# A change to a kernel

A Trainium2 kernel in raw Bass. Each change is traced through the code before it is run; then its result is given, and at the end why.

## The inputs

From the reference program:

~~~python
kernel_name = 'mk_flamingo_gated_d4_seqx_r8_f85d6c'
~~~

The reference program's inputs, by name, type and shape:

~~~text
x: float32 [128, 64, 128]
ctx_1024: float32 [128, 64, 128]
g_xattn: float32 [4]
g_ffn: float32 [4]
L0_xattn_gamma_x: float32 [128]
L0_xattn_beta_x: float32 [128]
L0_xattn_gamma_l: float32 [128]
L0_xattn_beta_l: float32 [128]
L0_xattn_Wq: float32 [128, 512]
L0_xattn_Wkv: float32 [128, 1024]
L0_xattn_Wo: float32 [512, 128]
L0_ffn_gate_w: float32 [8, 128]
L0_ffn_We: float32 [8, 128, 128]
L1_xattn_ln1_g: float32 [128]
L1_xattn_ln1_b: float32 [128]
L1_xattn_ln2_g: float32 [128]
L1_xattn_ln2_b: float32 [128]
L1_xattn_Wq: float32 [128, 128]
L1_xattn_Wk: float32 [128, 128]
L1_xattn_Wv: float32 [128, 128]
L1_xattn_Wfc: float32 [128, 128]
L1_ffn_W_fc: float32 [512, 128]
L1_ffn_W_proj: float32 [128, 512]
L2_xattn_Wk: float32 [128, 128]
L2_xattn_Wv: float32 [128, 128]
L2_xattn_bv: float32 [128]
L2_xattn_Wq: float32 [128, 128]
L2_xattn_bq: float32 [128]
L2_xattn_Wo: float32 [128, 128]
L2_xattn_bo: float32 [128]
L2_ffn_Wr: float32 [128, 8]
L2_ffn_br: float32 [8]
L2_ffn_W1: float32 [8, 128, 192]
L2_ffn_b1: float32 [8, 192]
L2_ffn_W2: float32 [8, 192, 128]
L2_ffn_b2: float32 [8, 128]
L3_xattn_WQ: float32 [128, 128]
L3_xattn_WK: float32 [128, 128]
L3_xattn_WV: float32 [128, 128]
L3_ffn_w_gate: float32 [384, 128]
L3_ffn_w_up: float32 [384, 128]
L3_ffn_w_down: float32 [128, 384]
~~~

## The kernel

This version passes the check below. Parts that the changes do not touch are left out, as marked.

~~~python
from contextlib import ExitStack
import concourse.bass as bass
from concourse import mybir
ALU = mybir.AluOpType
ACT = mybir.ActivationFunctionType
AX = mybir.AxisListType
F32 = mybir.dt.float32
I16 = mybir.dt.int16
U16 = mybir.dt.uint16
U32 = mybir.dt.uint32
P = 128
SEQ = 64
D = 128
PAIR = P // SEQ
EPS = 1e-5
EXPERTS = 8
GROUP = 4
GCOLS = GROUP * P
DUO = 2
H0, HD0 = 8, 64
INNER = H0 * HD0
HPAIRS = H0 // 2
VW = HD0 + 1
# ... lines 24 to 32 left out
C_IDENT, C_COS, C_SIN, C_IOTA, C_MASK8, C_CAUSAL, C_MHALF, C_HEAD, C_ONES = \
    0, 128, 192, 256, 264, 272, 336, 340, 342
C_END = C_ONES + 128
class Tile:
    def __init__(self, idx, par):
        self.idx, self.par = idx, par
    def has(self, k):
        return not isinstance(self.idx, int) or self.idx >= k
    def back(self, k):
        return Tile(self.idx - k, (self.par - k) % 2)
class Signal:
    def __init__(self, sem, per=1, base=0):
        self.sem, self.per, self.base = sem, per, base
# ... lines 46 to 52 left out
    def at(self, t):
        return self.sems[t.par]
# ... lines 55 to 57 left out
        for sem in self.sems:
            eng.wait_ge(sem, self.base + n // 2 * 16 * self.per)
def steps(eng, n, lead, lag, body):
    def fixed(s):
        body(lambda k: Tile(s + k, (s + k) % 2) if 0 <= s + k < n else None)
    first = (lag + 3) // 2 * 2
    end = first + (n - lead - first) // 2 * 2
    if end - first < 4:
        for s in range(-lead, n + lag):
            fixed(s)
        return
    for s in range(-lead, first):
        fixed(s)
    with eng.Fori(first // 2, end // 2) as i:
        for u in range(2):
            body(lambda k, u=u: Tile(i * 2 + (u + k), (u + k) % 2))
    for s in range(end, n + lag):
        fixed(s)
class Kit:
    def __init__(self, nc, ctx, args, out):
        self.nc, self.ctx, self.a, self.out = nc, ctx, args, out
        self.T = args["x"].shape[0] // PAIR
        self.psum = ctx.enter_context(nc.psum_tensor("banks", [P, 8, 512], F32))
        self.x = self.sb("x_tiles", [P, self.T, D])
        self.konst = self.sb("konst", [P, C_END])
        self.arena = self.sb("arena", [P, 30720])
        self.taken, self.fronts, self.sems, self.counted = 0, {}, {}, {}
        self.ident = self.konst[:, C_IDENT:C_IDENT + P]
        self.st = self.sb("bn_parts", [P, GROUP, 2, 6])
        self.mv = self.sb("mean_var", [P, GROUP, 2, 2])
        self.ve = self.sb("var_eps", [P, GROUP, 2])
        self.rstd = self.sb("rstd", [P, GROUP, 2])
        self.xh = self.sb("xhat", [P, GROUP, D])
# ... lines 91 to 93 left out
        self.ctxT_dram = nc.dram_tensor("ctxT_scratch", [self.T, P, P], F32, kind="Internal").ap()
# ... lines 95 to 97 left out
    def sb(self, name, shape, dt=F32):
        return self.ctx.enter_context(self.nc.sbuf_tensor(name, shape, dt))
    def sem(self, name):
        return self.ctx.enter_context(self.nc.semaphore(name))
# ... lines 102 to 105 left out
    def sig(self, n, name, per=1):
        sem, base = self.shared_sem(name)
        self.counted[name] = base + per * n
        return Signal(sem, per, base)
    def sigs(self, n, names):
        return {name: self.sig(n, name, per) for name, per in names.items()}
    def transfers(self, n, name, per=1):
        (even, base), (odd, _) = (self.shared_sem(name + side) for side in ("_even", "_odd"))
        for side in ("_even", "_odd"):
            self.counted[name + side] = base + n // 2 * 16 * per
        return Transfers(even, odd, base, per)
    def stage_memory(self):
        self.taken = 0
    def take(self, cols):
        a = self.arena[:, self.taken:self.taken + cols]
        self.taken += cols
        assert self.taken <= 30720, self.taken
        return a
# ... lines 124 to 127 left out
    def hold(self, eng):
        eng.sem_inc(self.gate_pass, 1)
def tile_stats(k, f, dve, t, slot):
    dve.bn_stats(k.st[:, slot, 0, :], k.x[:, t.idx, :]).then_inc(f["stats"].sem, 1)
    dve.wait_ge(*f["stats"](t))
    k.hold(dve)
    dve.bn_aggr(k.mv[:, slot, 0, :], k.st[:, slot, 0, :]).then_inc(f["aggr"].sem, 1)
# ... lines 135 to 138 left out
                       EPS * EPS if twice else EPS, ALU.mult, ALU.add).then_inc(f["vareps"].sem, 1)
    pool.wait_ge(*f["vareps"](t))
    pool.tensor_tensor(k.rstd[:, slot, 0:1], k.ve[:, slot, 0:1], k.konst[:, C_MHALF:C_MHALF + 1],
                       ALU.pow).then_inc(f["rstd_ready"].sem, 1)
def tile_xhat(k, f, dve, t, slot, out=None):
    dve.wait_ge(*f["rstd_ready"](t))
    dve.tensor_scalar(k.xh[:, slot, :] if out is None else out, k.x[:, t.idx, :], k.mv[:, slot, 0, 0:1],
                      k.rstd[:, slot, 0:1], ALU.subtract, ALU.mult).then_inc(f["xhat_ready"].sem, 1)
# ... lines 147 to 153 left out
    nc, a, ps = k.nc, k.a, k.psum
# ... lines 155 to 171 left out
    k.A = [sb("A2", [P, D]), sb("A3", [P, D])]
    k.B = [sb("B2", [P, D]), sb("B3", [P, D])]
    k.bqk, k.bout = sb("bqk", [P, 1]), sb("bout", [P, D])
# ... lines 175 to 229 left out
        for dst, src in loads[0::2]:
# ... lines 231 to 237 left out
        for dst, src in loads[1::2]:
# ... lines 239 to 244 left out
        for dst, src in ((k.wfc1[:, :], ps[:, 0, :]), (k.wpr1[:, :, :].rearrange("p c d -> p (c d)"), ps[:, 1, :]),
                         (woT, ps[:, 2, 0:D]), (k.wg0[:, :], ps[:, 2, 2 * D:2 * D + EXPERTS]),
                         (k.b1c[:, :], ps[:, 2, 3 * D:3 * D + CHUNKS2])):
# ... lines 248 to 262 left out
        for dst, src in ((k.wq0, wq_raw), (k.wk0, wk_raw)):
# ... lines 264 to 269 left out
        dve.tensor_reduce(q_max, q_raw, AX.X, ALU.max, apply_absolute_value=True).then_inc(dequant, 1)
# ... lines 271 to 318 left out
    return dict(sync=sync, scalar=scalar, vector=vector, tensor=tensor)
def attention0(k, no):
    nc, ps, T = k.nc, k.psum, k.T
# ... lines 322 to 324 left out
    two = lambda n: [k.take(n) for _ in range(2)]
# ... lines 326 to 332 left out
    V = [v.rearrange("p (b h e) -> p b h e", b=PAIR, e=VW) for v in two(PAIR * H0 * VW)]
    mx = k.take(PAIR * HPAIRS)
    prob = k.take(PAIR * 512).rearrange("p (b n) -> p b n", b=PAIR)
    probT = k.take(PAIR * 512).rearrange("p (b c n) -> p b c n", b=PAIR, c=HPAIRS)
    rec = k.take(H0)
    on = k.take(INNER)
# ... lines 339 to 344 left out
    preset = k.sem("L0_preset")
    ctx_dram = k.a["ctx_1024"].rearrange("(t b) s d -> t (b s) d", b=PAIR)
# ... lines 347 to 350 left out
        def body(at):
            if t := at(3):
                if t.has(2):
                    sp.wait_ge(*f["xT_psum"](t.back(2)))
                sp.dma_start(cin[t.par], ctx_dram[t.idx]).then_inc(ctx_loaded.at(t), 16)
            if t := at(1):
                sp.wait_ge(*s["z_ready"](t))
                sp.dma_start(k.z1T_dram[t.idx], z1o[t.par]).then_inc(k.z1T_stored.at(t), 16)
                sp.wait_ge(*s["ctxT_sb"](t))
                sp.dma_start(k.ctxT_dram[t.idx], cto[t.par]).then_inc(k.ctxT_stored.at(t), 16)
                sp.wait_ge(*s["kc"](t))
                if t.has(1):
                    sp.wait_ge(*s["ksin"](t.back(1)))
                for to, of in ((slice(0, 64), slice(64, P)), (slice(64, P), slice(0, 64))):
                    sp.dma_start(kr[to, :], kc[of, :]).then_inc(swapped.at(t), 16)
        steps(sp, T, 3, 1, body)
    def gpsimd(pool):
# ... lines 368 to 371 left out
        def body(at):
            if t := at(2):
                sl = t.par
                pool.wait_ge(*f["aggr"](t))
                k.hold(pool)
                pool.tensor_scalar(k.ve[:, sl, 0:1], k.mv[:, sl, 0, 1:2], 1.0 + EPS, EPS * EPS, ALU.mult, ALU.add)
                pool.tensor_scalar(k.ve[:, sl, 1:2], k.mv[:, sl, 1, 1:2], 1.0, EPS, ALU.mult, ALU.add)\
                    .then_inc(f["vareps"].sem, 1)
                pool.wait_ge(*f["vareps"](t))
                pool.tensor_tensor(k.rstd[:, sl, :], k.ve[:, sl, :],
                                   k.konst[:, C_MHALF:C_MHALF + 2], ALU.pow).then_inc(f["rstd_ready"].sem, 1)
# ... lines 383 to 395 left out
                    mm.then_inc(s["s_psum"].sem, 1)
# ... lines 397 to 417 left out
                mm.then_inc(s["q_psum"].sem, 1)
# ... lines 419 to 427 left out
                pe.transpose(ps[:, 4, 2 * P:3 * P], cin[t.par], k.ident).then_inc(f["xT_psum"].sem, 1)
# ... lines 429 to 433 left out
                mm.then_inc(s["out_psum"].sem, 1)
# ... lines 435 to 442 left out
                    mm.then_inc(s["pt_psum"].sem, 1)
# ... lines 444 to 452 left out
                    mm.then_inc(s["v_psum"].sem, 1)
# ... lines 454 to 465 left out
    def vector(dve):
        k.ready(dve)
        def body(at):
            if t := at(2):
                sl = t.par
# ... lines 471 to 473 left out
                dve.bn_stats(k.st[:, sl, 0, :], k.x[:, t.idx, :]).then_inc(f["stats"].sem, 1)
# ... lines 475 to 477 left out
                dve.bn_aggr(k.mv[:, sl, 0, :], k.st[:, sl, 0, :]).then_inc(f["aggr"].sem, 1)
# ... lines 479 to 481 left out
                dve.reciprocal(rec.rearrange("p (k h) -> p k h", k=2), heads[:, :, :, HD0]).then_inc(s["recip"].sem, 1)
# ... lines 483 to 491 left out
                    dve.tensor_reduce(m, sc, AX.X, ALU.max).then_inc(s["smax"].sem, 1)
# ... lines 493 to 495 left out
                        .then_inc(s["sshift"].sem, 1)
            if t := at(2):
                sl = t.par
# ... lines 499 to 507 left out
            if t := at(2):
                sl = t.par
# ... lines 510 to 520 left out
                    .then_inc(f["x_updated"].sem, 1)
# ... lines 522 to 542 left out
                    act.activation(prob[:, b], prob[:, b], ACT.Exp, scale=HD0 ** -0.5).then_inc(s["prob"].sem, 1)
# ... lines 544 to 566 left out
                        .then_inc(s["pt_sb"].sem, 1)
# ... lines 568 to 571 left out
                                   ACT.Copy).then_inc(s["v_sb"].sem, 1)
        steps(act, T, 2, 1, body)
    return dict(sync=sync, gpsimd=gpsimd, tensor=tensor, vector=vector, scalar=scalar)
def sub(g, j):
    return Tile(g.idx * GROUP + j, j % 2)
# ... lines 577 to 601 left out
def group_front(k, f, xTg, bank, twice=False):
    def dve_stats(dve, g, j):
        dve.bn_stats(k.st[:, j, 0, :], k.x[:, sub(g, j).idx, :]).then_inc(f["stats"].sem, 1)
# ... lines 605 to 608 left out
            dve.bn_aggr(k.mv[:, j, 0, :], k.st[:, j, 0, :]).then_inc(f["aggr"].sem, 1)
# ... lines 610 to 619 left out
    dve_part.stats, dve_part.aggr, dve_part.xhat = dve_stats, dve_aggr, dve_xhat
# ... lines 621 to 625 left out
                           EPS * EPS if twice else EPS, ALU.mult, ALU.add).then_inc(f["vareps"].sem, GROUP)
        pool.wait_ge(*f["vareps"](last))
        pool.tensor_tensor(k.rstd[:, :, 0], k.ve[:, :, 0], k.konst[:, C_MHALF:C_MHALF + GROUP],
                           ALU.pow).then_inc(f["rstd_ready"].sem, GROUP)
# ... lines 630 to 635 left out
        mm.then_inc(f["xT_psum"].sem, 1)
    def act_part(act, g):
        act.wait_ge(*f["xT_psum"](g))
        act.activation(xTg[g.par], k.psum[:, bank, :], ACT.Copy).then_inc(f["xT_sb"].sem, 1)
# ... lines 640 to 644 left out
class Combine:
# ... lines 646 to 651 left out
    def scalar(self, act, g, j, coef, bank):
        s, t = self.s, sub(g, j)
        act.wait_ge(*s["y_psum"](t))
        if t.has(2):
            act.wait_ge(*s["summed"](t.back(2), 1))
        for i, e in enumerate(self.experts[1]):
            act.activation(self.scaled[t.par][:, i * D:(i + 1) * D], self.k.psum[:, bank, i * D:(i + 1) * D],
                           ACT.Copy, scale=coef[:, j, e:e + 1]).then_inc(s["scaled"].sem, 1)
# ... lines 660 to 671 left out
    def vector(self, dve, g, j, coef, bank):
        s, t = self.s, sub(g, j)
        x, half = self.k.x[:, t.idx, :], self.half[t.par]
        def add(i, into, base):
# ... lines 676 to 689 left out
        dve.tensor_tensor(x, x, half, ALU.add).then_inc(self.f["x_updated"].sem, 1)
def experts0(k, no):
    ps, G = k.psum, k.T // GROUP
# ... lines 693 to 703 left out
    d_front, p_front, t_front, a_front = group_front(k, f, xTg, 0)
    wide = [P, GROUP, EXPERTS]
    def gpsimd(pool):
        def body(at):
            if g := at(2):
                p_front(pool, g)
            if g := at(0):
                for j in range(GROUP):
                    combine.gpsimd(pool, g, j)
# ... lines 713 to 763 left out
        def body(at):
            if g := at(2):
                for j in range(GROUP):
                    d_front.stats(dve, g, j)
                d_front.aggr(dve, g)
            def tile(j):
                if g := at(0):
                    combine.vector(dve, g, j, coef[g.par], 2 + j)
            if g := at(1):
                top_two(g)
            tile(0)
            if g := at(2):
                for j in range(GROUP):
                    d_front.xhat(dve, g, j)
            tile(1)
            if g := at(1):
                coefficients(g)
            tile(2)
            tile(3)
        steps(dve, G, 2, 0, body)
    def scalar(act):
        def body(at):
            for j in range(GROUP):
                if g := at(0):
                    if j == 0:
                        act.wait_ge(*s["coef"](g))
                    combine.scalar(act, g, j, coef[g.par], 6 + j % 2)
                if j == 0 and (g := at(1)):
                    act.wait_ge(*s["gap"](g))
                    act.activation(e, gap, ACT.Exp).then_inc(s["e"].sem, 1)
            if g := at(2):
                a_front(act, g)
        steps(act, G, 2, 0, body)
    return dict(gpsimd=gpsimd, tensor=tensor, vector=vector, scalar=scalar)
def attention1(k, no):
    ps, T = k.psum, k.T
# ... lines 800 to 802 left out
    two = lambda n: [k.take(n) for _ in range(2)]
    HALF = H1 // 2
# ... lines 805 to 810 left out
    mx = k.take(H1).rearrange("p (n h) -> p n h", n=2)
    prob = [v.rearrange("p (n h i) -> p n h i", n=2, h=HALF) for v in two(H1 * SEQ)]
    probT = k.take(H1 * SEQ).rearrange("p (n i) -> p n i", n=2)
    rec = k.take(H1)
    on, oT = k.take(D), k.take(D)
# ... lines 816 to 819 left out
    preset = k.sem("A1_preset")
    def sync(sp):
        def body(at):
            if t := at(3):
                if t.has(2):
                    sp.wait_ge(*s["vq_psum"](t.back(2)))
                for u in range(2):
                    sp.dma_start(zs[t.par][:, :, u, :], k.z1T_dram[t.idx].rearrange("p (b i) -> p b i", b=PAIR))\
                        .then_inc(loads[u].at(t), 16)
# ... lines 829 to 838 left out
        def body(at):
            if t := at(3):
                tile_rstd(k, f, pool, t, t.par, True)
# ... lines 842 to 850 left out
                        .then_inc(s["s_psum"].sem, 1)
            if t := at(-2):
                pe.wait_ge(*s["ot_sb"](t))
                pe.matmul(ps[:, 0, D:2 * D], oT, k.w1a[:, 3, :], start=True, stop=True).then_inc(s["out_psum"].sem, 1)
# ... lines 855 to 904 left out
    def vector(dve):
# ... lines 906 to 914 left out
        def body(at):
# ... lines 916 to 932 left out
            if t := at(-2):
                dve.wait_ge(*s["out_psum"](t))
                dve.scalar_tensor_tensor(out=k.x[:, t.idx, :], in0=ps[:, 0, D:2 * D], scalar=k.gates[:, 1:2],
                                         in1=k.x[:, t.idx, :], op0=ALU.mult, op1=ALU.add)\
                    .then_inc(f["x_updated"].sem, 1)
            if t := at(-1):
                dve.wait_ge(*s["recip"](t))
                dve.tensor_tensor(on.rearrange("p (n e) -> p n e", e=HD1), heads[:, :, 0:HD1],
                                  rec.unsqueeze(2).broadcast_to([P, H1, HD1]), ALU.mult).then_inc(s["onorm"].sem, 1)
            if t := at(2):
                dve.wait_ge(*s["k_psum"](t))
                dve.tensor_tensor(KM[t.par], ps[:, 2, 0:P].rearrange("p (n i) -> p n i", n=2).unsqueeze(2)
                                  .broadcast_to([P, 2, HALF, SEQ]),
                                  k.konst[:, C_MASK8:C_MASK8 + HALF].unsqueeze(1).unsqueeze(3)
                                  .broadcast_to([P, 2, HALF, SEQ]), ALU.mult).then_inc(s["km"].sem, 1)
# ... lines 948 to 950 left out
    def scalar(act):
        act.wait_ge(preset, 8)
        def body(at):
            if t := at(0):
                for n in range(2):
                    act.wait_ge(*s["sshift"](t, n + 1))
                    act.activation(prob[t.par][:, n], prob[t.par][:, n], ACT.Exp, scale=HD1 ** -0.5)\
                        .then_inc(s["prob"].sem, 1)
            if t := at(1):
                act.wait_ge(*s["vq_psum"](t))
                for b in range(PAIR):
                    rows = slice(64 * b, 64 * b + 64)
                    act.activation(QB[t.par][rows, :, b, :], ps[rows, 1, 0:P].rearrange("p (n i) -> p n i", n=2),
                                   ACT.Copy).then_inc(s["qb"].sem, 1)
                for h in range(2):
                    rows = slice(64 * h, 64 * h + 64)
                    act.activation(VB[t.par][rows, :, :, h, 0:HD1],
                                   ps[rows, 1, D:3 * D].rearrange("p (b n h e) -> p b n h e", b=PAIR, h=2,
                                                                  e=HD1)[:, :, :, h],
                                   ACT.Copy).then_inc(s["vb"].sem, 1)
            if t := at(0):
                for n in range(2):
                    act.wait_ge(*s["pt_psum"](t, n + 1))
                    act.activation(probT[:, n], ps[:, 5 + n, :], ACT.Copy).then_inc(s["pt_sb"].sem, 1)
            if t := at(-1):
                act.wait_ge(*s["ot_psum"](t))
                act.activation(oT, ps[:, 0, 0:D], ACT.Copy).then_inc(s["ot_sb"].sem, 1)
            if t := at(2):
                act.wait_ge(*f["xT_psum"](t))
                act.activation(zt[t.par], ps[:, 1, 3 * D:4 * D], ACT.Identity, scale=k.aff[:, 6:7],
                               bias=k.aff[:, 7:8]).then_inc(s["zt"].sem, 1)
# ... lines 982 to 1001 left out
def spiking1(k, no):
# ... lines 1003 to 1008 left out
    sq = [v.rearrange("p (c n) -> p c n", c=NC) for v in (k.take(NC * GCOLS) for _ in range(2))]
    count = [k.take(GCOLS) for _ in range(2)]
    edges = spike_thresholds()
    s = k.sigs(G, dict(h_psum=NC, relu=NC, sq=NC, y_psum=1, count=SPIKE_STEPS))
    d_front, p_front, t_front, a_front = group_front(k, f, xTg, 0)
    Y = 5
    def gpsimd(pool):
        def body(at):
            if g := at(3):
                p_front(pool, g)
        steps(pool, G, 3, 0, body)
    def tensor(pe):
        def body(at):
            if g := at(2):
                t_front(pe, g)
            if g := at(1):
                pe.wait_ge(*f["xT_sb"](g))
                for c in range(NC):
                    if g.has(1):
                        pe.wait_ge(*s["relu"](g.back(1), c + 1))
                    pe.matmul(ps[:, 1 + c, :], k.wfc1[:, c * P:(c + 1) * P], xTg[g.par], start=True, stop=True)\
                        .then_inc(s["h_psum"].sem, 1)
            if g := at(0):
                if g.has(2):
                    pe.wait_ge(*s["count"](g.back(2)))
                for j in range(GROUP):
                    for c in range(NC):
                        if j == 0:
                            pe.wait_ge(*s["sq"](g, c + 1))
                        mm = pe.matmul(ps[:, Y + g.par, j * P:(j + 1) * P], sq[g.par][:, c, j * P:(j + 1) * P],
                                       k.wpr1[:, c, :], start=c == 0, stop=c == NC - 1)
                mm.then_inc(s["y_psum"].sem, 1)
        steps(pe, G, 2, 0, body)
    def vector(dve):
        def fired(g, n):
            y, c = ps[:, Y + g.par, :], count[g.par]
            if n == 0:
                dve.wait_ge(*s["y_psum"](g))
                if g.has(2):
                    dve.wait_ge(*f["x_updated"](sub(g.back(2), GROUP - 1)))
                dve.tensor_scalar(c, y, edges[0], None, ALU.is_gt).then_inc(s["count"].sem, 1)
            else:
                dve.wait_ge(*s["count"](g, n))
                dve.scalar_tensor_tensor(out=c, in0=y, scalar=edges[n], in1=c, op0=ALU.is_gt, op1=ALU.add)\
                    .then_inc(s["count"].sem, 1)
        def update(g):
            dve.wait_ge(*s["count"](g))
            x = k.x[:, bass.ds(g.idx * GROUP, GROUP), :].rearrange("p j n -> p (j n)")
            dve.scalar_tensor_tensor(out=x, in0=count[g.par], scalar=k.spike_gate[:, :], in1=x, op0=ALU.mult,
                                     op1=ALU.add).then_inc(f["x_updated"].sem, GROUP)
        def body(at):
            g, new = at(-1), at(3)
            for n in range(GROUP):
                if new:
                    d_front.stats(dve, new, n)
                if g:
                    fired(g, n)
            if new:
                d_front.aggr(dve, new)
            if g:
                fired(g, SPIKE_STEPS - 1)
            if new:
                for j in range(GROUP):
                    d_front.xhat(dve, new, j)
            if g:
                update(g)
        steps(dve, G, 3, 1, body)
    def scalar(act):
        def body(at):
            if g := at(2):
                a_front(act, g)
            if g := at(1):
                for c in range(NC):
                    act.wait_ge(*s["h_psum"](g, c + 1))
                    if g.has(1):
                        act.wait_ge(*s["sq"](g.back(1), c + 1))
                    act.activation(relu[:, c, :], ps[:, 1 + c, :], ACT.Relu).then_inc(s["relu"].sem, 1)
                for c in range(NC):
                    act.wait_ge(*s["relu"](g, c + 1))
                    if c == 0 and g.has(2):
                        act.wait_ge(*s["y_psum"](g.back(2)))
# ... lines 1090 to 1282 stand in the diff
    ps, G = k.psum, k.T // GROUP
    f = group_signals(k, no)
    k.stage_memory()
    xTg = [k.take(GCOLS) for _ in range(2)]
    hT = [v.rearrange("p (c n) -> p c n", c=CHUNKS2) for v in (k.take(CHUNKS2 * GCOLS) for _ in range(2))]
    small = lambda: k.take(GROUP * EXPERTS).rearrange("p (j e) -> p j e", j=GROUP)
    score, shifted, expd, hits, coef = small(), small(), small(), small(), [small() for _ in range(2)]
    route = Route(k)
    smax, ssum, srec = k.take(GROUP), k.take(GROUP), k.take(GROUP)
    coefT = k.take(GCOLS)
    b2sum = [k.take(GCOLS) for _ in range(2)]
    combine = Combine(k, f, (range(0, EXPERTS, 2), range(1, EXPERTS, 2)), extra=True)
    y_psum = combine.s["y_psum"]
    s = k.sigs(G, dict(
        l_psum=1, score=1, smax=1, shifted=1, expd=1, ssum=1, srec=1, routing_prob=1, hits=1, coef=1, ct_psum=1,
        ct_sb=1, b2_psum=1, b2_sb=1, h_psum=CHUNKS2, h_sb=CHUNKS2))
    d_front, p_front, t_front, a_front = group_front(k, f, xTg, 0)
    wide = [P, GROUP, EXPERTS]
    def gpsimd(pool):
        def body(at):
            if g := at(2):
                p_front(pool, g)
            if g := at(0):
                pool.wait_ge(*s["b2_sb"](g))
                for j in range(GROUP):
                    combine.gpsimd(pool, g, j, b2sum[g.par])
        steps(pool, G, 2, 0, body)
    def tensor(pe):
# ... lines 1311 to 1318 left out
        def outputs(g, j):
            cols = slice(j * P, (j + 1) * P)
            t = sub(g, j)
            if t.has(2):
                pe.wait_ge(*f["x_updated"](t.back(2)))
            def out(e):
                return ps[:, 4 + t.par + 2 * (e % 2), (e // 2) * D:(e // 2 + 1) * D]
            for pair in range(EXPERTS // 2):
                both = (2 * pair, 2 * pair + 1)
                for e in both:
                    pe.matmul(out(e), hT[g.par][:, e, cols], k.w2a[:, e, :], start=True, stop=False)
                for e in both:
                    rows = slice(64 * (e % 2), 64 * (e % 2) + 64)
                    mm = pe.matmul(out(e), hT[g.par][rows, EXPERTS + pair, cols], k.w2b[rows, pair, :],
                                   start=False, stop=True)
            mm.then_inc(y_psum.sem, 1)
        def body(at):
# ... lines 1336 to 1339 left out
            if nxt:
                pe.wait_ge(*f["xT_sb"](nxt))
# ... lines 1342 to 1354 left out
            if nxt:
                hidden(nxt, 8)
                pe.wait_ge(*s["coef"](nxt))
                for j in range(GROUP):
                    mm = pe.transpose(ps[0:EXPERTS, 1, j * P:(j + 1) * P], coef[nxt.par][:, j], k.ident)
# ... lines 1360 to 1371 left out
    def vector(dve):
        def scores(g):
            dve.wait_ge(*s["l_psum"](g))
            dve.tensor_tensor(score, ps[:, 1, 0:GROUP * EXPERTS].rearrange("p (j e) -> p j e", j=GROUP),
                              k.br2[:, :].unsqueeze(1).broadcast_to(wide), ALU.add).then_inc(s["score"].sem, 1)
            dve.wait_ge(*s["score"](g))
            dve.tensor_reduce(smax, score, AX.X, ALU.max).then_inc(s["smax"].sem, 1)
            dve.wait_ge(*s["smax"](g))
            dve.tensor_tensor(shifted, score, smax.unsqueeze(2).broadcast_to(wide), ALU.subtract)\
                .then_inc(s["shifted"].sem, 1)
        def routing(g):
            dve.wait_ge(*s["expd"](g))
            dve.tensor_reduce(ssum, expd, AX.X, ALU.add).then_inc(s["ssum"].sem, 1)
            dve.wait_ge(*s["ssum"](g))
            dve.reciprocal(srec, ssum).then_inc(s["srec"].sem, 1)
# ... lines 1387 to 1393 left out
            dve.tensor_tensor(hits, route.hit[0], route.hit[1], ALU.add).then_inc(s["hits"].sem, 1)
            dve.wait_ge(*s["hits"](g))
            if g.has(2):
                dve.wait_ge(*f["x_updated"](sub(g.back(2), GROUP - 1)))
            dve.scalar_tensor_tensor(out=coef[g.par], in0=hits, scalar=k.gates[:, 6:7], in1=route.score,
                                     op0=ALU.mult, op1=ALU.mult).then_inc(s["coef"].sem, 1)
        def body(at):
            g, nxt, new = at(0), at(1), at(2)
            if new:
                for j in range(GROUP):
                    d_front.stats(dve, new, j)
                d_front.aggr(dve, new)
            if g:
                combine.vector(dve, g, 0, coef[g.par], 4)
            if nxt:
                scores(nxt)
            if new:
                for j in range(GROUP):
                    d_front.xhat(dve, new, j)
            if g:
                combine.vector(dve, g, 1, coef[g.par], 5)
            if nxt:
                routing(nxt)
            if g:
                combine.vector(dve, g, 2, coef[g.par], 4)
                combine.vector(dve, g, 3, coef[g.par], 5)
# ... lines 1420 to 1450 left out
def quantised3(k, no):
# ... lines 1452 to 1454 left out
    W = CHUNKS3 * GCOLS
# ... lines 1456 to 1462 left out
    gq, sig, sigq = [half(W) for _ in range(2)], [k.take(W) for _ in range(2)], k.take(W // 2).bitcast(U16)
# ... lines 1464 to 1475 left out
    scale = {n: sb(f"scale_{n}", [P, w]) for n, w in dict(x=1, ug=2, gs=1, o=1).items()}
# ... lines 1477 to 1486 left out
    d_front, p_front, _, _ = group_front(k, f, None, 0)
# ... lines 1488 to 1669 left out
    def scalar(act):
        def normalise(at):
            if g := at(1):
                act.wait_ge(*s["shift"](g))
                for j in range(GROUP):
                    act.activation(xhs[:, g.idx, j * P:(j + 1) * P], k.x[:, sub(g, j).idx, :], ACT.Identity,
                                   scale=affine[:, g.par, 0, j:j + 1],
                                   bias=affine[:, g.par, 1, j:j + 1]).then_inc(s["xhs"].sem, 1)
# ... lines 1678 to 1686 left out
        def second(at):
            if g := at(0):
                for c in range(CHUNKS3):
                    act.wait_ge(*s["c_psum"](g, c + 1))
                    k.hold(act)
                    act.activation(upq[:, g.idx, c * GCOLS:(c + 1) * GCOLS], ps[:, 1 + c, :], ACT.Copy,
                                   scale=inv["ug"][:, 0:1]).then_inc(s["upq"].sem, 1)
                if g.has(2):
                    act.wait_ge(*s["gs"](g.back(2)))
                for c in range(CHUNKS3):
                    act.wait_ge(*s["c_psum"](g, CHUNKS3 + c + 1))
                    act.activation(gq[g.par][:, c * GCOLS:(c + 1) * GCOLS], ps[:, 1 + CHUNKS3 + c, :], ACT.Copy,
                                   scale=inv["ug"][:, 1:2]).then_inc(s["gq"].sem, 1)
# ... lines 1700 to 1727 left out
def flamingo(nc, args, out, last=8):
    with ExitStack() as ctx:
# ... lines 1730 to 1744 left out
        def _(sp):
# ... lines 1746 to 1755 left out
        def _(pool):
            run(pool, "gpsimd")
        @block.tensor
        def _(pe):
            run(pe, "tensor")
        @block.vector
        def _(dve):
            run(dve, "vector")
        @block.scalar
        def _(act):
            run(act, "scalar")
def shape_constants():
# ... lines 1768 to 1776 left out
    rows = np.arange(P)
# ... lines 1778 to 1797 left out
~~~

## The check

Each version is built for the chip and then run in the instruction-level simulator with its race detector on. The run must end, and the outputs must be finite and agree with the reference within bounds. A version can fail by a data race, a semaphore race, a deadlock, NaN or inf, wrong values, a read of memory that it has not written, or a refusal by the build. The simulator fills memory that was never written with NaN and refuses most reads of bytes that still belong to an earlier tile.

## Change 1, to the kernel above

~~~diff
--- before.py
+++ after.py
@@ -1090,193 +1090,196 @@
                     act.activation(sq[g.par][:, c, :], relu[:, c, :], ACT.Square).then_inc(s["sq"].sem, 1)
         steps(act, G, 2, 0, body)
     return dict(gpsimd=gpsimd, tensor=tensor, vector=vector, scalar=scalar)
+def unrolled(n, lead, lag, body):
+    for s in range(-lead, n + lag):
+        body(lambda k: Tile(s + k, (s + k) % 2) if 0 <= s + k < n else None)
 def context_attention(layer):
     biased, masked = layer == 2, layer == 3
     SCALE = D ** -0.5
+    LEAD = 5
     def stage(k, no):
-        ps, N = k.psum, k.T // DUO
+        ps, G = k.psum, k.T // GROUP
         f = k.front(no)
-        f["xT_psum"] = k.sig(N, "xT_psum")
+        f.update(k.sigs(G, dict(xT_psum=1, xT_sb=1)))
         k.stage_memory()
         two = lambda n: [k.take(n) for _ in range(2)]
-        by_tile = lambda v: v.rearrange("p (j n) -> p j n", j=DUO)
-        xT, qT = two(DUO * P), two(DUO * P)
-        cT = [by_tile(v) for v in two(DUO * P)]
-        cr = [by_tile(v) for v in two(DUO * D)]
-        pT, uT = two(DUO * P), two(DUO * P)
-        prob, sm = [by_tile(v) for v in two(DUO * P)], [by_tile(v) for v in two(DUO * SEQ)]
-        xb = [by_tile(v) for v in two(DUO * D)]
-        mx, nb, rs, rec = two(DUO), two(DUO), two(DUO), two(DUO)
+        by_tile = lambda v: v.rearrange("p (j n) -> p j n", j=GROUP)
+        xh, xT, qT, pT = two(GCOLS), two(GCOLS), two(GCOLS), two(GCOLS)
+        cT = [k.take(GCOLS) for _ in range(4)]
+        VS = D + 1
+        vb = [by_tile(v) for v in two(GROUP * VS)]
+        prob = [by_tile(v) for v in two(GCOLS)]
+        sm, shifted = by_tile(k.take(GROUP * SEQ)), [by_tile(v) for v in two(GROUP * SEQ)]
+        xb = two(GCOLS)
+        mx, rec = two(GROUP), k.take(GROUP)
         A, B = k.A[layer - 2], k.B[layer - 2]
-        s = k.sigs(N, dict(
-            xT_sb=1, q_psum=1, q_sb=1, s_psum=1, smax=1, nb=1, prob=DUO * PAIR, pt_psum=1, pt_sb=1, u_psum=1,
-            u_sb=1, recip=1, out_psum=1))
+        XT, Q, S, V, PT, OUT = 0, 1, 2, 3, 4, 5
+        HALF = GROUP // 2
+        names = dict(q_psum=1, q_sb=1, s_psum=1, smax=1, sshift=1, prob=PAIR, pt_psum=1, pt_sb=1, v_psum=1, v_sb=1,
+                     recip=2, out_psum=2)
+        names["biased" if biased else "masked"] = 1
+        s = k.sigs(G, names)
         preset = k.sem(f"A{layer}_preset")
-        s["biased" if biased else "masked"] = k.sig(N, "biased" if biased else "masked")
-        cT_loaded, cr_loaded = k.transfers(N, "cT_loaded"), k.transfers(N, "cr_loaded")
-        ctx_dram = k.a["ctx_1024"].rearrange("(n j b) s d -> n (b s) j d", j=DUO, b=PAIR)
-        ctxT_dram = k.ctxT_dram.rearrange("(n j) p i -> n p j i", j=DUO)
-        def tile(d, j):
-            return Tile(d.idx * DUO + j, j)
-        def slots(d):
-            return slice(DUO * d.par, DUO * d.par + DUO)
+        cT_loaded = k.transfers(G, "cT_loaded")
+        ctxT_dram = k.ctxT_dram.rearrange("(n j) p i -> n p j i", j=GROUP)
+        d_front, p_front, _, _ = group_front(k, f, None, XT)
         def sync(sp):
             def body(at):
-                if d := at(2):
-                    if d.has(2):
-                        sp.wait_ge(*s["s_psum"](d.back(2)))
-                    sp.dma_start(cT[d.par], ctxT_dram[d.idx]).then_inc(cT_loaded.at(d), 16)
-                if d := at(1):
-                    if d.has(2):
-                        sp.wait_ge(*s["u_psum"](d.back(2)))
-                    sp.dma_start(cr[d.par], ctx_dram[d.idx]).then_inc(cr_loaded.at(d), 16)
-            steps(sp, N, 2, 0, body)
+                if g := at(4):
+                    if g.has(4):
+                        sp.wait_ge(*s["s_psum"](g.back(4)))
+                        sp.wait_ge(*s["v_psum"](g.back(4)))
+                    sp.dma_start(by_tile(cT[g.idx % 4]), ctxT_dram[g.idx]).then_inc(cT_loaded.at(g), 16)
+            unrolled(G, 4, 0, body)
         def gpsimd(pool):
             for n in range(2):
                 pool.memset(prob[n], 0.0).then_inc(preset, 1)
+                pool.memset(vb[n][:, :, D:VS], 1.0).then_inc(preset, 1)
             def body(at):
-                if d := at(4):
-                    pool.wait_ge(*f["aggr"](tile(d, DUO - 1)))
-                    k.hold(pool)
-                    pool.tensor_scalar(k.ve[:, slots(d), 0], k.mv[:, slots(d), 0, 1], 1.0, EPS, ALU.mult, ALU.add)\
-                        .then_inc(f["vareps"].sem, DUO)
-                    pool.wait_ge(*f["vareps"](tile(d, DUO - 1)))
-                    pool.tensor_tensor(k.rstd[:, slots(d), 0], k.ve[:, slots(d), 0],
-                                       k.konst[:, C_MHALF:C_MHALF + DUO], ALU.pow).then_inc(f["rstd_ready"].sem, DUO)
-                if biased and (d := at(0)):
-                    if d.has(2):
-                        pool.wait_ge(*f["x_updated"](tile(d.back(2), DUO - 1)))
+                if g := at(LEAD):
+                    p_front(pool, g)
+                if biased and (g := at(0)):
+                    if g.has(2):
+                        pool.wait_ge(*f["x_updated"](sub(g.back(2), GROUP - 1)))
                         k.hold(pool)
-                    pool.tensor_tensor(xb[d.par], k.x[:, bass.ds(d.idx * DUO, DUO), :],
-                                       k.bout[:, :].unsqueeze(1).broadcast_to([P, DUO, D]), ALU.add)\
+                    pool.tensor_tensor(by_tile(xb[g.par]), k.x[:, g.idx * GROUP:(g.idx + 1) * GROUP, :],
+                                       k.bout[:, :].unsqueeze(1).broadcast_to([P, GROUP, D]), ALU.add)\
                         .then_inc(s["biased"].sem, 1)
-            steps(pool, N, 4, 0, body)
+            unrolled(G, LEAD, 0, body)
         def tensor(pe):
+            pe.wait_ge(preset, 4)
             def body(at):
-                if d := at(-2):
-                    pe.wait_ge(*s["u_sb"](d))
-                    if d.has(2):
-                        pe.wait_ge(*f["x_updated"](tile(d.back(2), DUO - 1)))
-                    for j in range(DUO):
-                        mm = pe.matmul(ps[:, 6 + d.par, j * D:(j + 1) * D], uT[d.par][:, j * P:(j + 1) * P], B[:, :],
+                if g := at(2):
+                    pe.wait_ge(*s["q_sb"](g))
+                    pe.wait_ge(*cT_loaded(g))
+                    if g.has(1):
+                        pe.wait_ge(*s["masked" if masked else "sshift"](g.back(1)))
+                    for j in range(GROUP):
+                        for b in range(PAIR):
+                            cols = slice(j * P + b * SEQ, j * P + (b + 1) * SEQ)
+                            mm = pe.matmul(ps[64 * b:64 * b + 64, S, j * SEQ:(j + 1) * SEQ], qT[g.par][:, cols],
+                                           cT[g.idx % 4][:, cols], start=True, stop=True)
+                    mm.then_inc(s["s_psum"].sem, 1)
+                if g := at(3):
+                    pe.wait_ge(*f["xT_sb"](g))
+                    if g.has(1):
+                        pe.wait_ge(*s["q_sb"](g.back(1)))
+                    pe.matmul(ps[:, Q, :], A[:, :], xT[g.par], start=True, stop=True).then_inc(s["q_psum"].sem, 1)
+                if g := at(2):
+                    if g.has(1):
+                        pe.wait_ge(*s["v_sb"](g.back(1)))
+                    for j in range(GROUP):
+                        mm = pe.matmul(ps[:, V, j * D:(j + 1) * D], cT[g.idx % 4][:, j * P:(j + 1) * P], B[:, :],
                                        start=True, stop=True)
-                    mm.then_inc(s["out_psum"].sem, 1)
-                if d := at(-1):
-                    pe.wait_ge(*s["pt_sb"](d))
-                    pe.wait_ge(*cr_loaded(d))
-                    if d.has(1):
-                        pe.wait_ge(*s["u_sb"](d.back(1)))
-                    for j in range(DUO):
-                        cols = slice(j * P, (j + 1) * P)
-                        mm = pe.matmul(ps[:, 5, cols], cr[d.par][:, j], pT[d.par][:, cols], start=True, stop=True)
-                    mm.then_inc(s["u_psum"].sem, 1)
-                if d := at(0):
-                    pe.wait_ge(*s["prob"](d))
-                    if d.has(1):
-                        pe.wait_ge(*s["pt_sb"](d.back(1)))
-                    for j in range(DUO):
-                        mm = pe.transpose(ps[:, 4, j * P:(j + 1) * P], prob[d.par][:, j], k.ident)
+                    mm.then_inc(s["v_psum"].sem, 1)
+                if g := at(4):
+                    pe.wait_ge(*f["xhat_ready"](sub(g, GROUP - 1)))
+                    if g.has(1):
+                        pe.wait_ge(*f["xT_sb"](g.back(1)))
+                    for j in range(GROUP):
+                        mm = pe.transpose(ps[:, XT, j * P:(j + 1) * P], xh[g.par][:, j * D:(j + 1) * D], k.ident)
+                    mm.then_inc(f["xT_psum"].sem, 1)
+                if g := at(1):
+                    pe.wait_ge(*s["prob"](g))
+                    if g.has(1):
+                        pe.wait_ge(*s["pt_sb"](g.back(1)))
+                    for j in range(GROUP):
+                        mm = pe.transpose(ps[:, PT, j * P:(j + 1) * P], prob[g.par][:, j], k.ident)
                     mm.then_inc(s["pt_psum"].sem, 1)
-                if d := at(1):
-                    pe.wait_ge(*s["q_sb"](d))
-                    pe.wait_ge(*cT_loaded(d))
-                    if d.has(2):
-                        pe.wait_ge(*s["prob"](d.back(2)))
-                    for j in range(DUO):
-                        for b in range(PAIR):
-                            cols = slice(b * SEQ, (b + 1) * SEQ)
-                            mm = pe.matmul(ps[64 * b:64 * b + 64, 2 + d.par, j * SEQ:(j + 1) * SEQ],
-                                           qT[d.par][:, j * P + b * SEQ:j * P + (b + 1) * SEQ],
-                                           cT[d.par][:, j, cols], start=True, stop=True)
-                    mm.then_inc(s["s_psum"].sem, 1)
-                if d := at(2):
-                    pe.wait_ge(*s["xT_sb"](d))
-                    if d.has(1):
-                        pe.wait_ge(*s["q_sb"](d.back(1)))
-                    pe.matmul(ps[:, 1, 0:DUO * P], A[:, :], xT[d.par], start=True, stop=True)\
-                        .then_inc(s["q_psum"].sem, 1)
-                if d := at(3):
-                    pe.wait_ge(*f["xhat_ready"](tile(d, DUO - 1)))
-                    if d.has(1):
-                        pe.wait_ge(*s["xT_sb"](d.back(1)))
-                    for j in range(DUO):
-                        mm = pe.transpose(ps[:, 0, j * P:(j + 1) * P], k.xh[:, DUO * d.par + j, :], k.ident)
-                    mm.then_inc(f["xT_psum"].sem, 1)
-            steps(pe, N, 3, 2, body)
+                if g := at(0):
+                    pe.wait_ge(*s["pt_sb"](g))
+                    pe.wait_ge(*s["v_sb"](g))
+                    for j in range(GROUP):
+                        if g.has(1) and j % HALF == 0:
+                            pe.wait_ge(*f["x_updated"](sub(g.back(1), j + HALF - 1)))
+                        mm = pe.matmul(ps[:, OUT + j // HALF, j % HALF * VS:(j % HALF + 1) * VS],
+                                       pT[g.par][:, j * P:(j + 1) * P], vb[g.par][:, j], start=True, stop=True)
+                        if j % HALF == HALF - 1:
+                            mm.then_inc(s["out_psum"].sem, 1)
+            unrolled(G, 4, 0, body)
         def vector(dve):
+            def update(g):
+                for h in range(2):
+                    dve.wait_ge(*s["out_psum"](g, h + 1))
+                    sums = ps[:, OUT + h, 0:HALF * VS].rearrange("p (j n) -> p j n", n=VS)[:, :, D]
+                    dve.reciprocal(rec[:, h * HALF:(h + 1) * HALF], sums).then_inc(s["recip"].sem, 1)
+                if biased:
+                    dve.wait_ge(*s["biased"](g))
+                for j in range(GROUP):
+                    if j % HALF == 0:
+                        dve.wait_ge(*s["recip"](g, j // HALF + 1))
+                        k.hold(dve)
+                    x = k.x[:, g.idx * GROUP + j, :]
+                    dve.scalar_tensor_tensor(out=x, in0=ps[:, OUT + j // HALF, j % HALF * VS:j % HALF * VS + D],
+                                             scalar=rec[:, j:j + 1],
+                                             in1=xb[g.par][:, j * D:(j + 1) * D] if biased else x,
+                                             op0=ALU.mult, op1=ALU.add).then_inc(f["x_updated"].sem, 1)
+            def softmax(g):
+                dve.wait_ge(*s["s_psum"](g))
+                src = by_tile(ps[:, S, 0:GROUP * SEQ])
+                if masked:
+                    dve.tensor_tensor(sm, src, k.konst[:, C_CAUSAL:C_CAUSAL + SEQ].unsqueeze(1)
+                                      .broadcast_to([P, GROUP, SEQ]), ALU.mult).then_inc(s["masked"].sem, 1)
+                    dve.wait_ge(*s["masked"](g))
+                    src = sm
+                dve.tensor_reduce(mx[g.par], src, AX.X, ALU.max).then_inc(s["smax"].sem, 1)
+                dve.wait_ge(*s["smax"](g))
+                if g.has(2):
+                    dve.wait_ge(*s["prob"](g.back(2)))
+                dve.tensor_tensor(shifted[g.par], src, mx[g.par].unsqueeze(2).broadcast_to([P, GROUP, SEQ]),
+                                  ALU.subtract).then_inc(s["sshift"].sem, 1)
             def body(at):
-                if d := at(4):
-                    for j in range(DUO):
-                        dve.bn_stats(k.st[:, DUO * d.par + j, 0, :], k.x[:, tile(d, j).idx, :])\
-                            .then_inc(f["stats"].sem, 1)
-                if d := at(-1):
-                    dve.wait_ge(*s["u_psum"](d))
-                    dve.tensor_copy(uT[d.par], ps[:, 5, 0:DUO * P]).then_inc(s["u_sb"].sem, 1)
-                if d := at(4):
-                    dve.wait_ge(*f["stats"](tile(d, DUO - 1)))
-                    k.hold(dve)
-                    for j in range(DUO):
-                        sl = DUO * d.par + j
-                        dve.bn_aggr(k.mv[:, sl, 0, :], k.st[:, sl, 0, :]).then_inc(f["aggr"].sem, 1)
-                if d := at(1):
-                    dve.wait_ge(*s["s_psum"](d))
-                    src = ps[:, 2 + d.par, 0:DUO * SEQ].rearrange("p (j n) -> p j n", j=DUO)
-                    if masked:
-                        dve.tensor_tensor(sm[d.par], src, k.konst[:, C_CAUSAL:C_CAUSAL + SEQ].unsqueeze(1)
-                                          .broadcast_to([P, DUO, SEQ]), ALU.mult).then_inc(s["masked"].sem, 1)
-                        dve.wait_ge(*s["masked"](d))
-                        src = sm[d.par]
-                    dve.tensor_reduce(mx[d.par], src, AX.X, ALU.max).then_inc(s["smax"].sem, 1)
-                if d := at(1):
-                    dve.wait_ge(*s["smax"](d))
-                    dve.tensor_scalar(nb[d.par], mx[d.par], -SCALE, None, ALU.mult).then_inc(s["nb"].sem, 1)
-                if d := at(-2):
-                    dve.wait_ge(*s["out_psum"](d))
+                new, now, old = at(LEAD), at(2), at(-1)
+                if new:
+                    for j in range(GROUP):
+                        d_front.stats(dve, new, j)
+                    d_front.aggr(dve, new)
+                if old:
+                    update(old)
+                if now:
+                    softmax(now)
+                if new:
+                    if new.has(2):
+                        dve.wait_ge(*f["xT_psum"](new.back(2)))
+                    for j in range(GROUP):
+                        tile_xhat(k, f, dve, sub(new, j), j, out=xh[new.par][:, j * D:(j + 1) * D])
+            unrolled(G, LEAD, 1, body)
+        def scalar(act):
+            act.wait_ge(preset, 4)
+            def body(at):
+                if g := at(3):
+                    act.wait_ge(*s["q_psum"](g))
+                    if g.has(2):
+                        act.wait_ge(*s["s_psum"](g.back(2)))
                     if biased:
-                        dve.wait_ge(*s["biased"](d))
-                    for j in range(DUO):
-                        x = k.x[:, tile(d, j).idx, :]
-                        dve.scalar_tensor_tensor(out=x, in0=ps[:, 6 + d.par, j * D:(j + 1) * D],
-                                                 scalar=rec[d.par][:, j:j + 1], in1=xb[d.par][:, j] if biased else x,
-                                                 op0=ALU.mult, op1=ALU.add).then_inc(f["x_updated"].sem, 1)
-                if d := at(4):
-                    if d.has(2):
-                        dve.wait_ge(*f["xT_psum"](d.back(2)))
-                    for j in range(DUO):
-                        tile_xhat(k, f, dve, tile(d, j), DUO * d.par + j)
-                if d := at(0):
-                    dve.wait_ge(*s["prob"](d))
-                    if d.has(2):
-                        dve.wait_ge(*f["x_updated"](tile(d.back(2), DUO - 1)))
-                        k.hold(dve)
-                    dve.reciprocal(rec[d.par], rs[d.par]).then_inc(s["recip"].sem, 1)
-            steps(dve, N, 4, 2, body)
-        def scalar(act):
-            act.wait_ge(preset, 2)
-            def body(at):
-                if d := at(0):
-                    act.wait_ge(*s["pt_psum"](d))
-                    act.activation(pT[d.par], ps[:, 4, 0:DUO * P], ACT.Copy).then_inc(s["pt_sb"].sem, 1)
-                if d := at(1):
-                    act.wait_ge(*s["nb"](d))
-                    for j in range(DUO):
-                        for b in range(PAIR):
-                            rows = slice(64 * b, 64 * b + 64)
-                            src = sm[d.par][rows, j] if masked else ps[rows, 2 + d.par, j * SEQ:(j + 1) * SEQ]
-                            act.activation(prob[d.par][rows, j, b * SEQ:(b + 1) * SEQ], src, ACT.Exp, scale=SCALE,
-                                           bias=nb[d.par][rows, j:j + 1], accum_out=rs[d.par][rows, j:j + 1])\
-                                .then_inc(s["prob"].sem, 1)
-                if d := at(2):
-                    act.wait_ge(*s["q_psum"](d))
-                    if biased:
-                        act.activation(qT[d.par], ps[:, 1, 0:DUO * P], ACT.Identity, bias=k.bqk[:, :])\
+                        act.activation(qT[g.par], ps[:, Q, :], ACT.Identity, bias=k.bqk[:, :])\
                             .then_inc(s["q_sb"].sem, 1)
                     else:
-                        act.activation(qT[d.par], ps[:, 1, 0:DUO * P], ACT.Copy).then_inc(s["q_sb"].sem, 1)
-                if d := at(3):
-                    act.wait_ge(*f["xT_psum"](d))
-                    act.activation(xT[d.par], ps[:, 0, 0:DUO * P], ACT.Copy).then_inc(s["xT_sb"].sem, 1)
-            steps(act, N, 3, 0, body)
+                        act.activation(qT[g.par], ps[:, Q, :], ACT.Copy).then_inc(s["q_sb"].sem, 1)
+                if g := at(2):
+                    act.wait_ge(*s["v_psum"](g))
+                    if g.has(2):
+                        act.wait_ge(*s["out_psum"](g.back(2)))
+                    act.activation(vb[g.par][:, :, 0:D], by_tile(ps[:, V, :]), ACT.Copy).then_inc(s["v_sb"].sem, 1)
+                if g := at(4):
+                    act.wait_ge(*f["xT_psum"](g))
+                    if g.has(2):
+                        act.wait_ge(*s["q_psum"](g.back(2)))
+                    act.activation(xT[g.par], ps[:, XT, :], ACT.Copy).then_inc(f["xT_sb"].sem, 1)
+                if g := at(2):
+                    act.wait_ge(*s["sshift"](g))
+                    if g.has(2):
+                        act.wait_ge(*s["pt_psum"](g.back(2)))
+                    for b in range(PAIR):
+                        rows = slice(64 * b, 64 * b + 64)
+                        act.activation(prob[g.par][rows, :, b * SEQ:(b + 1) * SEQ], shifted[g.par][rows], ACT.Exp,
+                                       scale=SCALE).then_inc(s["prob"].sem, 1)
+                if g := at(1):
+                    act.wait_ge(*s["pt_psum"](g))
+                    if g.has(2):
+                        act.wait_ge(*s["out_psum"](g.back(2)))
+                    act.activation(pT[g.par], ps[:, PT, :], ACT.Copy).then_inc(s["pt_sb"].sem, 1)
+            unrolled(G, 4, 0, body)
         return dict(sync=sync, gpsimd=gpsimd, tensor=tensor, vector=vector, scalar=scalar)
     return stage
 def experts2(k, no):
~~~

### Trace

1. Hunks, in order.
 - `unrolled` is new: a static loop over s in [-lead, n+lag) with `Tile(s + k, (s + k) % 2)`.
 - The setup moves from DUO to GROUP. Buffers: `xh, xT, qT, pT` in twos, `cT` in fours, `vb` with a ones column, `prob`, `sm`, `shifted`, `xb`, `mx`, one `rec`. Banks 0 to 4 are XT, Q, S, V, PT, and 5 and 6 are OUT.
 - sync drops `cr` and loads `cT[g.idx % 4]` with a lead of 4 on `cT_loaded`.
 - gpsimd adds memsets of `vb[n][:, :, D:VS]`, uses `p_front`, and widens `biased`.
 - tensor has S, Q, V, XT, PT, OUT in a new order.
 - vector has `update` and `softmax`. `nb` and `uT` are gone.
 - scalar has q, v, xT, prob, pT.

2. Space. 8·512 + 4·512 + 2·516 + 2·512 + 256 + 512 + 2·512 + 8 + 4 = 10004 columns, against 30720. The OUT banks use 2·129 = 258 of 512 fp32. Both fit.

3. Does any engine cycle exist? PE at step s waits for q_sb(s+2), xT_sb(s+3), v_sb(s+1), prob(s+1) and pt_sb(s), all produced at ACT step s-1. It also waits for xhat_ready(s+4) and for masked or sshift(s+1) from DVE step s-1, and for x_updated(s-1) from DVE step s. DVE at step s waits for out_psum(s-1) from PE step s-1, then for s_psum(s+2), the first PE item of step s. It then waits for rstd_ready(s+5), Pool step s, whose need is aggr(s+5), already issued at the head of DVE step s. ACT at step s waits for v_psum(s+2), out_psum(s), sshift(s+2) and pt_psum(s+1), from PE and DVE step s. At s=-4 only XT(0) runs on PE, after DVE's xhat(0) at s=-5. The last trip, s=G on DVE, is only update(G-1). No cycle appears.

4. PSUM banks. S(g) waits for `s["masked" if masked else "sshift"](g.back(1))`, and those are the last readers of bank 2: masked layers reduce from `sm`, the biased layer subtracts from `src` last. Q waits q_sb, V waits v_sb, XT waits xT_sb and PT waits pt_sb of the previous group. OUT at j=0 waits `f["x_updated"](sub(g.back(1), 1))`, so bank 5 has been read; at j=2 it waits for tile 3, so bank 6 has been read. DVE reads bank 5 while PE writes bank 6, which are different banks. These orders hold.

5. `rec` has one copy. Could `dve.reciprocal` for g overwrite values still used by group g-1? out_psum(g, 1) follows PE's wait on x_updated(g-1, tile 1), and out_psum(g, 2) follows tile 3. Each half is therefore finished.

6. SBUF pairs. `vb[g.par]` is rewritten after out_psum(g-2), `pT` likewise, `prob` after pt_psum(g-2), `shifted` after prob(g-2), `xT` after q_psum(g-2), `qT` after s_psum(g-2), `xh` after xT_psum(g-2), `xb` after x_updated(g-2). The ones column is written only by the memset, and `pe.wait_ge(preset, 4)` counts two memsets for each of two n. ACT writes columns 0:D only. `sm` is rewritten only after DVE's own wait on `stats` or `recip`, raised by instructions that DVE issued after those that read it.

7. Values. V = ctx·B comes from stationary cT (features by tokens) and moving B; OUT = prob·V with the row sum in column 128. This is the old (prob·ctx)·B, regrouped. The off-diagonal blocks of prob stay 0 from the memset. The exponent SCALE·(s - max) equals the old bias form. The S matmul writes partitions 64·b onward, each closed at once by start and stop. The operands are SBUF for PE, and DVE takes at most one PSUM tensor.

8. The cT slots. Load g reuses slot g % 4 after s_psum(g-4) and v_psum(g-4), both of its PE readers. The bytes are guarded.

9. The cT semaphores. `cT_loaded = k.transfers(G, "cT_loaded")` makes exactly two: `_even` and `_odd`, and `at` returns `self.sems[t.par]`. Does one semaphore carry only one load in flight? Sync trips by hand, from base b:
 - s=-4, g=0, no wait: cT[0], even +16.
 - s=-3, g=1, no wait: cT[1], odd +16.
 - s=-2, g=2: `if g.has(4)` is false, no wait: cT[2], even +16.
 - s=-1, g=3, no wait: cT[3], odd +16.
 - s=0, g=4 waits s_psum(0), v_psum(0): even +16.

 PE's first wait, `pe.wait_ge(*cT_loaded(0))` at s=-2, sits on the even semaphore. The `__call__` body of Transfers is left out, but the final total `n // 2 * 16 * per` on each side fixes 16 per load, so load 0 is awaited at b+16. At that time loads 0 and 2 may both be raising even.

10. Does anything order load 2 after load 0's completion? Both go out on the same sync queue. The Trainium skill's page on DMA: Bandwidth & Descriptors states that completion is not FIFO per issuing engine, and that two DMAs in flight on one semaphore let a wait pass on a mixture of their increments; it asks for one semaphore per in-flight slot. Ten increments of load 0 and six of load 2 reach b+16 while part of cT[0] has not landed. The old code escaped this: load d=2 first waited for s_psum(0), and PE issues S(0) only after cT_loaded(0), so even was settled at b+16.

11. Does the steady state repair it? Load 4 waits s_psum(0), hence for load 0's count, but not for load 2. Loads 2 and 4 then overlap on even, as do 3 and 5 on odd. With four slots and two semaphores the overlap goes on through the middle trips. The last loads do the same.

12. Would it surface as wrong data instead? The bytes usually land before PE arrives, since PE first needs xhat, transpose and q. The fault of counting exists independently of timing, because the sync stream reaches load 2 without any wait.

13. Forecast. The biased and masked arithmetic, the banks and the engine order look sound. The weak place is the four-deep prefetch on two parity semaphores: a wait at b+16 that increments of load 0 and load 2 can both meet. It arises at the first trips of layer 2's context attention on every schedule, ahead of any value effect. The expectation is a semaphore race report; the remaining doubt is how the detector treats two DMAs of one queue.

Verdict before the run: it fails with a semaphore race (chance of passing: 14 in 100).

### Result

The version failed with a semaphore race.

~~~text
SemaphoreRace: PE (I-3317) waits for semaphore $181 cT_loaded_even >= 16, which can be met by SP (I-271) (incremented it to 16) and also by SP (I-273) (incremented it to 32): on hardware the wait may pass after either.
~~~

## Trying a fix

Steps 9 to 11 found it: PE's wait on `cT_loaded_even >= 16` counts load 0 (SP I-271, to 16), while load 2 (SP I-273, to 32) is issued without ordering. Each load needs its same-parity predecessor landed first; waiting on `cT_loaded(g.back(2))` keeps all four slots.

~~~diff
--- before.py
+++ after.py
@@ -1130,4 +1130,6 @@
                         sp.wait_ge(*s["s_psum"](g.back(4)))
                         sp.wait_ge(*s["v_psum"](g.back(4)))
+                    if g.has(2):
+                        sp.wait_ge(*cT_loaded(g.back(2)))
                     sp.dma_start(by_tile(cT[g.idx % 4]), ctxT_dram[g.idx]).then_inc(cT_loaded.at(g), 16)
             unrolled(G, 4, 0, body)
~~~

Load g now starts only after load g-2 has brought its parity semaphore to its full count, so no uncounted increment can meet PE's earlier wait, in the first trips or later. The odd side and both layers share the cure. Totals, buffers and slot waits stay unchanged, and a wait for an already issued DMA closes no cycle. The remaining risk is a second fault hidden in the new pipeline, or in left-out helper code. Chance of passing: 85 in 100.

The patched version passed the check.

The run confirms that the added wait removes the semaphore race, and no second fault showed; the patched version was not run on a chip. The patch cures the fault. It gives up the overlap of load g with load g-2, so at most two loads are in flight. "Each load needs its same-parity predecessor landed first" holds while two semaphores serve four slots and a wait does not count all the loads sharing a semaphore; one semaphore per slot would also do. Matching I-271 and I-273 to loads 0 and 2 is likely, not printed.

## Why change 1 failed

An increment that a wait does not count is safe when it is ordered after that wait, or after the increments that the wait counted. It races only when it is ordered after neither. This is the rule of the check, and it agrees with the Trainium skill's page "DMA: Bandwidth & Descriptors". The old lines had the first order, through `s_psum` of `d.back(2)`; load 2 in change 1 had neither; the patch supplies the second. A chip can be harmed: the page reports stale partitions on trn2 from this sharing.

The trace in hindsight. The forecast was right, by the right cause. Steps 9 and 10 decided it, and they hold; the printed values put b at 0. The space sum recounts to 10004, and the step offsets in step 3 hold. Step 9 rested on the left-out body of Transfers, inferring 16 per load from the printed total; the message confirms it. Step 12's remark on usual landing times is a guess. Step 13 doubted how two DMAs of one queue are treated; the result settles that their increments of one semaphore are not taken as ordered, and the patched version passes once a wait orders the two loads. The message does not name the layer, so layer 2 is only likely.

To carry over. When a prefetch of DMA loads is made deeper, compare the loads that can be in flight with the completion semaphores, and, where a wait does not count all the loads sharing a semaphore, check that each load that it does not count is issued only after the earlier load's full count has been waited for.
